# A change to a kernel

A Trainium2 kernel in raw Bass. Each change is traced through the code before it is run; then its result is given, and at the end why.

## The inputs

From the reference program:

~~~python
kernel_name = 'mk_adj_resnorm_d4_adj_r2_0f8e0a'
~~~

The reference program's inputs, by name, type and shape:

~~~text
x: float32 [64, 128, 384]
adj: float32 [64, 128, 128]
L0_gnn_Wq: float32 [384, 384]
L0_gnn_bq: float32 [384]
L0_gnn_Wk: float32 [384, 384]
L0_gnn_bk: float32 [384]
L0_gnn_Wv: float32 [384, 384]
L0_gnn_bv: float32 [384]
L0_gnn_beta: float32 []
L1_gnn_Wl: float32 [2, 384, 384]
L1_gnn_bl: float32 [2, 384]
L1_gnn_Ws: float32 [2, 384, 384]
L1_gnn_bs: float32 [2, 384]
L1_gnn_Wr: float32 [2, 384, 384]
L1_gnn_br: float32 [2, 384]
L1_gnn_ln_w: float32 [2, 384]
L1_gnn_ln_b: float32 [2, 384]
L2_gnn_Wq: float32 [384, 384]
L2_gnn_Wk: float32 [384, 384]
L2_gnn_Wv: float32 [384, 384]
L2_gnn_bv: float32 [384]
L2_gnn_Wo: float32 [384, 384]
L2_gnn_bo: float32 [384]
L3_gnn_W_left: float32 [2, 384, 384]
L3_gnn_W_right: float32 [2, 384, 384]
L3_gnn_W_lin: float32 [2, 384, 384]
L3_gnn_b_lin: float32 [2, 384]
L3_gnn_ln_a: float32 [2, 384]
L3_gnn_ln_b: float32 [2, 384]
~~~

## The kernel

This version passes the check below. Parts that the changes do not touch are left out, as marked.

~~~python
from contextlib import ExitStack
import concourse.bass as bass
from concourse import mybir
F32 = mybir.dt.float32
F32R = mybir.dt.float32r
ALU = mybir.AluOpType
ACT = mybir.ActivationFunctionType
AX_X = mybir.AxisListType.X
P = 128
D = 384
CH = D // P
H = 12
HD = D // H
HC = P // HD
GA, GB = 0, 1
# ... lines 16 to 25 left out
        self.sem, self.per = sem, per
    def at(self, pair, k):
        return pair * self.per + k
def later(pair):
    return not isinstance(pair, int) or pair > 0
# ... lines 31 to 36 left out
def split_matmul(pe, out, terms):
    last = None
    n = len(terms)
    for i, (sh, sl, mh, ml) in enumerate(terms):
        pe.matmul(out, sl, mh, start=(i == 0), stop=False)
        pe.matmul(out, sh, ml, start=False, stop=False)
        last = pe.matmul(out, sh, mh, start=False, stop=(i == n - 1))
    return last
class Core:
# ... lines 46 to 49 left out
        self.psum = ctx.enter_context(nc.psum_tensor("psum", [P, 8, 512], F32))
# ... lines 51 to 76 left out
    def res_of(self, pair, g=None):
        if g is None:
# ... lines 79 to 81 left out
class Stage:
    def __init__(self, core, name, ctx, x_dram, y_dram, next_mats):
# ... lines 84 to 92 left out
        self.y_summed = t("y_summed", 2)
# ... lines 94 to 124 left out
    def outer_stats(self, dve, p, g):
        core = self.core
        dve.wait_ge(self.y_summed.sem, self.y_summed.at(p, g + 1))
# ... lines 128 to 131 left out
    def outer_norm(self, pool, p, g):
# ... lines 133 to 142 left out
        if g == GA:
            if later(p):
# ... lines 145 to 152 left out
    def load_x(self, sp, q):
        if later(q):
            sp.wait_ge(self.in_used.sem, self.in_used.at(q, 0))
        sp.dma_start(self.core.x_in[:, :, :], pair_of(self.x_pairs, q)).then_inc(self.x_loaded.sem, 16)
    def load_residual(self, sp, q):
        if later(q):
            sp.wait_ge(self.res_loaded.sem, self.res_loaded.at(q, 0))
        if later(q - RING + 1):
            sp.wait_ge(self.y_summed.sem, self.y_summed.at(q - RING + 1, 0))
        sp.dma_start(self.core.res_of(q), pair_of(self.x_pairs, q)).then_inc(self.res_loaded.sem, 16)
    def setup_load(self, sp, out, src):
        sp.dma_start(out, src).then_inc(self.setup_loaded, 16)
# ... lines 165 to 169 left out
class AttentionStage(Stage):
    W_Q, W_K, W_V, W_O = range(4)
    def __init__(self, core, name, ctx, x_dram, y_dram, next_mats, adj_pairs, masked, vectors):
        super().__init__(core, name, ctx, x_dram, y_dram, next_mats)
        self.masked = masked
        self.adj_pairs = adj_pairs
        self.vectors = vectors
        self.mats = 3 if masked else 4
# ... lines 178 to 183 left out
        self.qT = sb("qT", [P, CH, 2 * P])
        self.kT = sb("kT", [P, CH, 2 * P])
        self.v = sb("v", [P, 2, H, HD + 1])
        self.scores = sb("scores", [P, 2, H, P])
        self.probs = sb("probs", [P, 2, H, P])
        self.pT = sb("pT", [P, H, P])
        self.neg_max = sb("neg_max", [P, 2, H])
        self.abs_max = sb("abs_max", [P, 2, H])
        self.row_inv = sb("row_inv", [P, 2, H])
        self.row_scale = sb("row_scale", [P, 2, H])
        self.heads_out = sb("heads_out", [P, 2, D])
        self.oT_high = sb("oT_high", [P, CH, P], F32R)
        self.oT_low = sb("oT_low", [P, CH, P], F32R)
        self.q_bias = sb("q_bias", [P, CH])
        self.q_bias_scaled = sb("q_bias_scaled", [P, CH])
        self.k_bias = sb("k_bias", [P, CH])
        self.v_bias = sb("v_bias", [P, D])
        self.o_bias = sb("o_bias", [P, D])
        self.beta = sb("beta", [P, 1])
        self.q_scale = float(HD) ** -0.5 if masked else float(D) ** -0.5
        self.adj_loaded = t("adj_loaded", 16)
        self.edge_step = t("edge_step", 2)
        self.edge_ready = t("edge_ready", 1)
        self.x_biased = t("x_biased", 1)
        self.xT_done = self.in_used = t("xT_done", 2)
        self.q_done = t("q_done", 2)
        self.k_done = t("k_done", 2)
        self.v_done = t("v_done", 2)
        self.scores_done = t("scores_done", 2)
        self.pT_done = t("pT_done", 6)
        self.pv_done = t("pv_done", 2)
        self.oT_done = t("oT_done", 2)
        self.proj_done = t("proj_done", 2)
        self.xT_high_ready = t("xT_high_ready", 2)
        self.q_ready = t("q_ready", 3)
        self.probs_ready = t("probs_ready", 6)
        self.pT_ready = t("pT_ready", 6)
        self.oT_high_ready = t("oT_high_ready", 2)
        self.xT_low_ready = t("xT_low_ready", 2)
        self.k_ready = t("k_ready", 3)
        self.v_ready = t("v_ready", 2)
        self.scores_ready = t("scores_ready", 4)
        self.max_ready = t("max_ready", 4)
        self.absmax_ready = t("absmax_ready", 2)
        self.inv_ready = t("inv_ready", 2)
        self.scale_ready = t("scale_ready", 2)
        self.heads_ready = t("heads_ready", 2)
        self.oT_low_ready = t("oT_low_ready", 2)
        self.bias_scaled = self.sem("bias_scaled")
        self.ones_set = self.sem("ones_set")
    def sync(self, sp):
        core, v = self.core, self.vectors
        last = core.pairs - 1
        self.load_x(sp, 0)
        sp.dma_start(self.adj_in[:, :, :], pair_of(self.adj_pairs, 0)).then_inc(self.adj_loaded.sem, 16)
        self.setup_load(sp, self.v_bias[:, :], row(v["v_bias"]))
        if self.masked:
            self.setup_load(sp, self.q_bias[:, :], v["q_bias"])
            self.setup_load(sp, self.k_bias[:, :], v["k_bias"])
            self.setup_load(sp, self.beta[:, :], row(v["beta"], 1))
        else:
            self.setup_load(sp, self.o_bias[:, :], row(v["o_bias"]))
        if self.next_mats:
            sp.wait_ge(self.low_split, self.mats)
            core.load_raw(sp, self.next_mats)
        def loads(q):
            self.load_x(sp, q)
            if later(q):
                sp.wait_ge(self.edge_ready.sem, self.edge_ready.at(q, 0))
            sp.dma_start(self.adj_in[:, :, :], pair_of(self.adj_pairs, q)).then_inc(self.adj_loaded.sem, 16)
            self.load_residual(sp, q)
        self.load_residual(sp, 0)
        loads(1)
        loads(2)
        self.store(sp, 0)
        with sp.Fori(3, core.pairs) as q:
            loads(q)
            self.store(sp, q - 2)
        self.store(sp, last - 1)
        self.store(sp, last)
        sp.wait_ge(self.y_stored.sem, self.y_stored.at(core.pairs, 0))
    def tensor(self, pe):
        core, ps = self.core, self.core.psum
        wh, wl = core.weight_high, core.weight_low
        xh, xl = self.xT_high, self.xT_low
# ... lines 269 to 320 stand in the diff
            for b in range(3):
                pe.wait_ge(self.pT_ready.sem, self.pT_ready.at(p, 3 * g + b + 1))
                for i in range(4):
                    pos = 4 * b + i
                    h = (pos % CH) * HC + pos // CH
                    mm = pe.matmul(ps[:, bank, h * (HD + 1):(h + 1) * (HD + 1)], self.pT[:, pos, :],
                                   self.v[:, g, h, :], start=True, stop=True)
            mm.then_inc(self.pv_done.sem, 1)
        def transpose_out(p, g, bank):
            pe.wait_ge(self.heads_ready.sem, self.heads_ready.at(p, g + 1))
            for c in range(CH):
                mm = pe.transpose(ps[:, bank, c * P:(c + 1) * P], self.heads_out[:, g, c * P:(c + 1) * P],
                                  core.ident[:, :])
            mm.then_inc(self.oT_done.sem, 1)
        def project_out(p, g, bank):
            pe.wait_ge(self.oT_low_ready.sem, self.oT_low_ready.at(p, g + 1))
            split_matmul(pe, ps[:, bank, 0:D], [
                (self.oT_high[:, c, :], self.oT_low[:, c, :], wh[:, self.W_O, c, :], wl[:, self.W_O, c, :])
                for c in range(CH)]).then_inc(self.proj_done.sem, 1)
        def attend(p, n):
            if n is not None:
# ... lines 342 to 394 stand in the diff
            attend(p, p + 1)
        attend(core.pairs - 1, None)
    def scalar(self, act):
        core, ps = self.core, self.core.psum
        def x_high(n):
            for half, chunks in ((0, slice(0, 2)), (1, slice(2, 3))):
                act.wait_ge(self.xT_done.sem, self.xT_done.at(n, half + 1))
                width = (chunks.stop - chunks.start) * 2 * P
                act.activation(self.xT_high[:, chunks, :].rearrange("p c t -> p (c t)"), ps[:, 6 + half, 0:width],
                               ACT.Copy).then_inc(self.xT_high_ready.sem, 1)
        def q_out(n):
            for m in range(CH):
                act.wait_ge(self.q_done.sem, self.q_done.at(n, 1 if m < 2 else 2))
                src = ps[:, m // 2, (m % 2) * 2 * P:(m % 2) * 2 * P + 2 * P]
                if self.masked:
                    act.activation(self.qT[:, m, :], src, ACT.Identity, scale=self.q_scale,
                                   bias=self.q_bias_scaled[:, m:m + 1]).then_inc(self.q_ready.sem, 1)
                else:
                    act.activation(self.qT[:, m, :], src, ACT.Copy,
                                   scale=self.q_scale).then_inc(self.q_ready.sem, 1)
        def exponentials(p, g):
            for pos in range(H):
                if pos % 6 == 0:
                    act.wait_ge(self.max_ready.sem, self.max_ready.at(p, 2 * g + pos // 6 + 1))
                ins = act.activation(self.probs[:, g, pos, :], self.scores[:, g, pos, :], ACT.Exp,
                                     bias=self.neg_max[:, g, pos:pos + 1])
                if pos % 4 == 3:
                    ins.then_inc(self.probs_ready.sem, 1)
# ... lines 423 to 429 stand in the diff
            act.activation(self.oT_high[:, :, :].rearrange("p c q -> p (c q)"), ps[:, bank, 0:D],
                           ACT.Copy).then_inc(self.oT_high_ready.sem, 1)
        def attend(p, n):
            if n is not None:
# ... lines 434 to 446 stand in the diff
            act.wait_ge(self.bias_scaled, 1)
        q_out(0)
        attend(0, 1)
        with act.Fori(1, core.pairs - 1) as p:
            attend(p, p + 1)
        attend(core.pairs - 1, None)
    def vector(self, dve):
        core, ps = self.core, self.core.psum
        def x_low(n):
            for half, chunks in ((0, slice(0, 2)), (1, slice(2, 3))):
                dve.wait_ge(self.xT_high_ready.sem, self.xT_high_ready.at(n, half + 1))
                width = (chunks.stop - chunks.start) * 2 * P
                flat = "p c t -> p (c t)"
                dve.tensor_tensor(self.xT_low[:, chunks, :].rearrange(flat), ps[:, 6 + half, 0:width],
                                  self.xT_high[:, chunks, :].rearrange(flat).bitcast(F32),
                                  ALU.subtract).then_inc(self.xT_low_ready.sem, 1)
        def k_out(n, banks):
            for m in range(CH):
                dve.wait_ge(self.k_done.sem, self.k_done.at(n, 1 if m < 2 else 2))
                src = ps[:, banks[m // 2], (m % 2) * 2 * P:(m % 2) * 2 * P + 2 * P]
                if self.masked:
                    dve.tensor_scalar(self.kT[:, m, :], src, self.k_bias[:, m:m + 1], None,
                                      ALU.add).then_inc(self.k_ready.sem, 1)
                else:
                    dve.tensor_copy(self.kT[:, m, :], src).then_inc(self.k_ready.sem, 1)
# ... lines 472 to 478 stand in the diff
            if later(p):
                dve.wait_ge(self.pT_done.sem, self.pT_done.at(p, 0))
            dve.wait_ge(self.scores_done.sem, self.scores_done.at(p, g + 1))
# ... lines 482 to 488 stand in the diff
                dve.tensor_reduce(self.neg_max[:, g, 6 * half:6 * half + 6],
                                  self.scores[:, g, 6 * half:6 * half + 6, :], AX_X, ALU.max,
                                  negate=True).then_inc(self.max_ready.sem, 1)
        def largest(p, g):
            dve.wait_ge(self.scores_ready.sem, self.scores_ready.at(p, 2 * g + 2))
            dve.tensor_reduce(self.abs_max[:, g, :], self.scores[:, g, :, :], AX_X, ALU.max,
                              apply_absolute_value=True).then_inc(self.absmax_ready.sem, 1)
        def heads(p, g, bank):
            dve.wait_ge(self.pv_done.sem, self.pv_done.at(p, g + 1))
            out = ps[:, bank, 0:H * (HD + 1)].rearrange("p (h d) -> p h d", d=HD + 1)
            dve.reciprocal(self.row_inv[:, g, :].rearrange("p (h o) -> p h o", o=1),
                           out[:, :, HD:HD + 1]).then_inc(self.inv_ready.sem, 1)
            dve.wait_ge(self.inv_ready.sem, self.inv_ready.at(p, g + 1))
            scale = self.row_inv
            if not self.masked:
                dve.wait_ge(self.absmax_ready.sem, self.absmax_ready.at(p, g + 1))
                dve.scalar_tensor_tensor(
                    out=self.row_scale[:, g, :].rearrange("p (c i) -> p c i", i=HC),
                    in0=self.abs_max[:, g, :].rearrange("p (i c) -> p c i", c=CH), scalar=0.0,
                    in1=self.row_inv[:, g, :].rearrange("p (c i) -> p c i", i=HC),
                    op0=ALU.not_equal, op1=ALU.mult).then_inc(self.scale_ready.sem, 1)
                dve.wait_ge(self.scale_ready.sem, self.scale_ready.at(p, g + 1))
                scale = self.row_scale
            if later(p):
                dve.wait_ge(self.y_summed.sem, self.y_summed.at(p, 0))
            dve.tensor_tensor(self.heads_out[:, g, :].rearrange("p (h d) -> p h d", d=HD), out[:, :, 0:HD],
                              spread(scale[:, g, :], [P, H, HD]), ALU.mult).then_inc(self.heads_ready.sem, 1)
        def o_low(p, g, bank):
            dve.wait_ge(self.oT_high_ready.sem, self.oT_high_ready.at(p, g + 1))
            flat = "p c q -> p (c q)"
            dve.tensor_tensor(self.oT_low[:, :, :].rearrange(flat), ps[:, bank, 0:D],
                              self.oT_high[:, :, :].rearrange(flat).bitcast(F32),
                              ALU.subtract).then_inc(self.oT_low_ready.sem, 1)
        def add_residual(p, g, bank):
            if self.masked:
                dve.wait_ge(self.res_loaded.sem, self.res_loaded.at(p, 16))
            else:
                dve.wait_ge(self.x_biased.sem, self.x_biased.at(p, 1))
            if later(p):
                dve.wait_ge(self.y_ready.sem, self.y_ready.at(p, 0))
            if self.masked:
                dve.wait_ge(self.heads_ready.sem, self.heads_ready.at(p, g + 1))
                block = self.heads_out[:, g, :]
            else:
                dve.wait_ge(self.proj_done.sem, self.proj_done.at(p, g + 1))
                block = ps[:, bank, 0:D]
            dve.tensor_tensor(core.y[:, g, :], block, core.res_of(p, g), ALU.add).then_inc(self.y_summed.sem, 1)
            self.outer_stats(dve, p, g)
        def attend(p, n):
            if n is not None:
# ... lines 539 to 566 stand in the diff
        dve.wait_ge(self.setup_loaded, self.setup_count)
# ... lines 568 to 574 stand in the diff
        attend(0, 1)
        with dve.Fori(1, core.pairs - 1) as p:
            attend(p, p + 1)
        attend(core.pairs - 1, None)
    def gpsimd(self, pool):
        core = self.core
        def bias_x(n):
            pool.wait_ge(self.res_loaded.sem, self.res_loaded.at(n, 16))
            pool.tensor_tensor(core.res_of(n), core.res_of(n), spread(self.o_bias[:, :], [P, 2, D]),
                               ALU.add).then_inc(self.x_biased.sem, 1)
        def edges(n):
            if self.masked:
                pool.wait_ge(core.consts, CONSTS)
                pool.wait_ge(self.adj_loaded.sem, self.adj_loaded.at(n, 16))
                pool.tensor_scalar(self.edge_tmp[:, :, :], self.adj_in[:, :, :], 0.0, NEG, ALU.is_le,
                                   ALU.mult).then_inc(self.edge_step.sem, 1)
                if later(n):
                    pool.wait_ge(self.scores_ready.sem, self.scores_ready.at(n, 0))
                pool.tensor_tensor(self.edge_bias[:, :, :], self.adj_in[:, :, :],
                                   spread(self.beta[:, 0:1], [P, 2, P]), ALU.mult).then_inc(self.edge_step.sem, 1)
                pool.wait_ge(self.edge_step.sem, self.edge_step.at(n, 2))
                pool.tensor_tensor(self.edge_bias[:, :, :], self.edge_bias[:, :, :], self.edge_tmp[:, :, :],
                                   ALU.add).then_inc(self.edge_ready.sem, 1)
            else:
                pool.wait_ge(self.adj_loaded.sem, self.adj_loaded.at(n, 16))
                if later(n):
                    pool.wait_ge(self.scores_ready.sem, self.scores_ready.at(n, 0))
                pool.tensor_tensor(self.edge_bias[:, :, :], self.adj_in[:, :, :], self.adj_in[:, :, :],
                                   ALU.add).then_inc(self.edge_ready.sem, 1)
        pool.memset(self.v[:, :, :, :], 1.0).then_inc(self.ones_set, 1)
        pool.wait_ge(self.setup_loaded, self.setup_count)
        edges(0)
        if not self.masked:
            bias_x(0)
        def around(p):
            edges(p + 1)
            if not self.masked:
                bias_x(p + 1)
            self.outer_norm(pool, p, GA)
            self.outer_norm(pool, p, GB)
        around(0)
        with pool.Fori(1, core.pairs - 1) as p:
            around(p)
        self.outer_norm(pool, core.pairs - 1, GA)
        self.outer_norm(pool, core.pairs - 1, GB)
def run_stage(nc, stage):
    with nc.Block() as block:
        @block.sync
        def _(sp):
            stage.sync(sp)
        @block.gpsimd
        def _(pool):
            stage.gpsimd(pool)
        @block.scalar
        def _(act):
            stage.scalar(act)
        @block.vector
        def _(dve):
            stage.vector(dve)
        @block.tensor
        def _(pe):
            stage.tensor(pe)
    nc.clear_and_free_semaphores(stage.handles)
    nc.all_engine_barrier()
def build_constants(nc, core, w_first):
    with nc.Block() as block:
        @block.gpsimd
        def _(pool):
            pool.memset(core.ident[:, :], 0.0).then_inc(core.consts, 1)
            pool.memset(core.half_neg[:, :], -0.5)
            pool.memset(core.ln_eps[:, :], LN_EPS)
            pool.memset(core.digcn_eps[:, :], DIGCN_EPS)
            pool.memset(core.unbiased[:, :], float(D) / (D - 1))
            pool.memset(core.half_pos[:, :], 0.5).then_inc(core.consts, 1)
            pool.wait_ge(core.consts, 2)
            pool.affine_select(out=core.ident[:, :], in_=core.ident[:, :], compare_op=ALU.not_equal, fill=1.0,
                               base=0, pattern=[[-1, P]], channel_multiplier=1).then_inc(core.consts, 1)
            pool.wait_ge(core.consts, CONSTS)
        @block.sync
        def _(sp):
            core.load_raw(sp, w_first)
class DigcnStage(Stage):
# ... lines 657 to 718 left out
    def sync(self, sp):
# ... lines 720 to 734 left out
        def loads(q):
            self.load_x(sp, q)
            if later(q):
                sp.wait_ge(self.adj_loaded.sem, self.adj_loaded.at(q, 0))
            if later(q - 1):
# ... lines 740 to 752 left out
    def tensor(self, pe):
        core, ps = self.core, self.core.psum
        wh, wl = core.weight_high, core.weight_low
        def transpose_h(s, g, p, free):
            src = core.x_in[:, g, :] if s == 0 else self.h1[:, g, :]
# ... lines 758 to 761 left out
            free()
            for c in range(CH):
                mm = pe.transpose(ps[:, 5 + g, c * P:(c + 1) * P], src[:, c * P:(c + 1) * P], core.ident[:, :])
            mm.then_inc(self.hT_done[s].sem, 1)
        def similarity(s, graphs, p, free):
            free()
            for g in graphs:
                pe.wait_ge(self.hT_ready[s].sem, self.hT_ready[s].at(p, g + 1))
                for c in range(CH):
                    mm = pe.matmul(ps[:, 7, g * P:(g + 1) * P], self.hT[:, g, c, :], self.hT[:, g, c, :],
                                   start=(c == 0), stop=(c == CH - 1))
            mm.then_inc(self.u_done[s].sem, 1)
        def linear(s, g, p, r, free):
            if r == 0:
                pe.wait_ge(self.hT_low_ready[s].sem, self.hT_low_ready[s].at(p, g + 1))
            free(r)
            hh, hl = self.hT_high[:, 2 * s + g, :, :], self.hT_low[:, 2 * s + g, :, :]
            split_matmul(pe, ps[:, r, 0:D], [
                (hh[:, c, :], hl[:, c, :], wh[:, 3 * s + r, c, :], wl[:, 3 * s + r, c, :])
                for c in range(CH)]).then_inc(self.linear_done[s].sem, 1)
        def transpose_delta(s, g, p, free):
            pe.wait_ge(self.delta_ready[s].sem, self.delta_ready[s].at(p, g + 1))
            free()
            pe.transpose(ps[:, 4, 0:P], self.delta[:, 2 * s + g, :], core.ident[:, :]).then_inc(
                self.dT_done[s].sem, 1)
        def context(s, g, p, free):
            pe.wait_ge(self.dT_ready[s].sem, self.dT_ready[s].at(p, g + 1))
            free()
            for r in range(3):
                pe.wait_ge(self.linear_ready[s].sem, self.linear_ready[s].at(p, 3 * g + r + 1))
                mm = pe.matmul(ps[:, 3, 0:D], self.delta_T[:, s, r, :], self.linear[:, s, r, :],
                               start=(r == 0), stop=(r == 2))
            mm.then_inc(self.ctx_done[s].sem, 1)
# ... lines 795 to 812 left out
        def interleaved(p, n):
            more = n is not None
            if more:
                transpose_h(0, GA, n, lambda: pe.wait_ge(self.hT_ready[1].sem, self.hT_ready[1].at(p, 1)))
                transpose_h(0, GB, n, lambda: later(p) and pe.wait_ge(self.hT_ready[1].sem, self.hT_ready[1].at(p, 0)))
# ... lines 818 to 855 left out
    def scalar(self, act):
        core, ps = self.core, self.core.psum
        def h_out(s, g, p, free):
            act.wait_ge(self.hT_done[s].sem, self.hT_done[s].at(p, g + 1))
            free()
# ... lines 861 to 884 left out
        def interleaved(p, n):
            more = n is not None
            if more:
                h_out(0, GA, n, lambda: act.wait_ge(self.hT_low_ready[1].sem, self.hT_low_ready[1].at(p, 1)))
                h_out(0, GB, n, lambda: later(p) and act.wait_ge(self.hT_low_ready[1].sem, self.hT_low_ready[1].at(p, 0)))
# ... lines 890 to 902 left out
    def vector(self, dve):
        core, ps = self.core, self.core.psum
# ... lines 905 to 946 left out
        def add_residual(g, p):
            dve.wait_ge(self.z_ready[1].sem, self.z_ready[1].at(p, g + 1))
            dve.wait_ge(self.res_loaded.sem, self.res_loaded.at(p, 16))
            if later(p):
                dve.wait_ge(self.y_ready.sem, self.y_ready.at(p, 0))
            dve.scalar_tensor_tensor(out=core.y[:, g, :], in0=self.z_out[:, 2 + g, :], scalar=0.0,
                                     in1=core.res_of(p, g),
                                     op0=ALU.max, op1=ALU.add).then_inc(self.y_summed.sem, 1)
            self.outer_stats(dve, p, g)
# ... lines 956 to 974 left out
        def interleaved(p, n):
            more = n is not None
# ... lines 977 to 995 left out
            add_residual(GA, p)
# ... lines 997 to 1014 left out
            add_residual(GB, p)
# ... lines 1016 to 1022 left out
    def gpsimd(self, pool):
# ... lines 1024 to 1069 left out
        def interleaved(p, n):
            more = n is not None
# ... lines 1072 to 1093 left out
class GraphAttentionStage(Stage):
# ... lines 1095 to 1166 left out
    def sync(self, sp):
# ... lines 1168 to 1181 left out
        def loads(q):
            self.load_x(sp, q)
            if later(q):
                sp.wait_ge(self.edge_ready.sem, self.edge_ready.at(q, 0))
            load_adjT(q)
            if later(q):
                sp.wait_ge(self.adj_loaded.sem, self.adj_loaded.at(q, 0))
            if later(q - 1):
# ... lines 1190 to 1202 left out
    def tensor(self, pe):
        core, ps = self.core, self.core.psum
        wh, wl = core.weight_high, core.weight_low
        LEFT, LIN = 0, 2
        def transpose_h(s, p, bank):
            src = [core.x_in[:, g, :] if s == 0 else self.h1[:, g, :] for g in (GA, GB)]
            for c in range(CH):
                for g in (GA, GB):
# ... lines 1211 to 1213 left out
                    mm = pe.transpose(ps[:, bank + c // 2, at:at + P], src[g][:, c * P:(c + 1) * P],
                                      core.ident[:, :])
                if c >= 1:
                    mm.then_inc(self.hT_done[s].sem, 1)
        def left_right(s, p, m):
            hh, hl = self.hT_high[:, s, :, :], self.hT_low[:, s, :, :]
            cols = slice(m * P, (m + 1) * P)
            for side in range(2):
                w = 3 * s + LEFT + side
                mm = split_matmul(pe, ps[:, m, side * 2 * P:(side + 1) * 2 * P], [
                    (wh[:, w, c, cols], wl[:, w, c, cols], hh[:, c, :], hl[:, c, :]) for c in range(CH)])
            mm.then_inc(self.m_done[s].sem, 1)
        def linear(s, p, g):
            w = 3 * s + LIN
            tok = slice(g * P, (g + 1) * P)
            split_matmul(pe, ps[:, 4 + g, 0:D], [
                (self.hT_high[:, s, c, tok], self.hT_low[:, s, c, tok], wh[:, w, c, :], wl[:, w, c, :])
                for c in range(CH)]).then_inc(self.linear_done[s].sem, 1)
        def scores(s, p):
            pe.wait_ge(self.m_low_ready[s].sem, self.m_low_ready[s].at(p, 3))
            for g in (GA, GB):
                tok = slice(g * P, (g + 1) * P)
                mm = split_matmul(pe, ps[:, 3, g * 2 * P:(g + 1) * 2 * P], [
# ... lines 1237 to 1239 left out
            mm.then_inc(self.u_done[s].sem, 1)
        def transpose_delta(s, p, bank):
            pe.wait_ge(self.delta_ready[s].sem, self.delta_ready[s].at(p, 2))
            for g in (GA, GB):
                mm = pe.transpose(ps[:, bank, g * P:(g + 1) * P], self.delta[:, s, g, :], core.ident[:, :])
            mm.then_inc(self.dT_done[s].sem, 1)
# ... lines 1246 to 1250 left out
        def interleaved(q, p):
            one, two = q is not None, p is not None
            if one:
                pe.wait_ge(self.x_loaded.sem, self.x_loaded.at(q, 16))
                if two:
                    if later(p):
# ... lines 1257 to 1259 left out
                if two:
                    if later(p):
                        pe.wait_ge(self.dT_ready[1].sem, self.dT_ready[1].at(p, 0))
                left_right(0, q, 2)
                if two:
                    if later(p):
# ... lines 1266 to 1270 left out
            if one:
# ... lines 1272 to 1274 left out
                if two:
                    if later(p):
# ... lines 1277 to 1311 left out
    def scalar(self, act):
        core, ps = self.core, self.core.psum
        M_ORDER = (2, 0, 1)
        def h_high(s, p, bank):
            for half, chunks in ((0, slice(0, 2)), (1, slice(2, 3))):
                act.wait_ge(self.hT_done[s].sem, self.hT_done[s].at(p, half + 1))
                width = (chunks.stop - chunks.start) * 2 * P
                act.activation(self.hT_high[:, s, chunks, :].rearrange("p c t -> p (c t)"),
                               ps[:, bank + half, 0:width], ACT.Copy).then_inc(self.hT_high_ready[s].sem, 1)
# ... lines 1321 to 1337 left out
        def interleaved(q, p):
            one, two = q is not None, p is not None
# ... lines 1340 to 1367 left out
    def vector(self, dve):
        core, ps = self.core, self.core.psum
        M_ORDER = (2, 0, 1)
        def h_low(s, p, bank):
            for half, chunks in ((0, slice(0, 2)), (1, slice(2, 3))):
                dve.wait_ge(self.hT_high_ready[s].sem, self.hT_high_ready[s].at(p, half + 1))
                width = (chunks.stop - chunks.start) * 2 * P
                flat = "p c t -> p (c t)"
                dve.tensor_tensor(self.hT_low[:, s, chunks, :].rearrange(flat), ps[:, bank + half, 0:width],
# ... lines 1377 to 1435 left out
        def add_residual(p, g):
            dve.wait_ge(self.z_ready[1].sem, self.z_ready[1].at(p, g + 1))
            dve.wait_ge(self.res_loaded.sem, self.res_loaded.at(p, 16))
            if later(p):
                dve.wait_ge(self.y_ready.sem, self.y_ready.at(p, 0))
            dve.scalar_tensor_tensor(out=core.y[:, g, :], in0=self.z_out[:, 1, g, :], scalar=0.0,
                                     in1=core.res_of(p, g),
                                     op0=ALU.max, op1=ALU.add).then_inc(self.y_summed.sem, 1)
            self.outer_stats(dve, p, g)
        def interleaved(q, p, r):
            one, two, rest = q is not None, p is not None, r is not None
# ... lines 1447 to 1465 left out
            if rest:
                add_residual(r, GA)
# ... lines 1468 to 1475 left out
            if rest:
                add_residual(r, GB)
# ... lines 1478 to 1495 left out
    def gpsimd(self, pool):
        core = self.core
        def edges(q):
            pool.wait_ge(self.adj_loaded.sem, self.adj_loaded.at(q, 16))
            pool.wait_ge(self.adjT_loaded.sem, self.adjT_loaded.at(q, 16))
            for side in range(2):
                if side == 0:
                    src = self.adj[:, bass.ds(q % 2, 1), :, :].rearrange("p o g j -> p (o g) j")
                else:
                    src = self.adj_T[:, :, :]
                dst = self.edge[:, bass.ds(q % 2, 1), :, side, :]
                dst = dst.rearrange("p o g j -> p (o g) j") if len(dst.shape) == 4 else dst
                pool.tensor_tensor(dst, src, spread(self.mask[:, side, :], [P, 2, P]),
# ... lines 1509 to 1532 left out
        def interleaved(q, p, r):
            one, two, rest = q is not None, p is not None, r is not None
# ... lines 1535 to 1616 left out
~~~

## The check

Each version is built for the chip and then run in the instruction-level simulator with its race detector on. The run must end, and the outputs must be finite and agree with the reference within bounds. A version can fail by a data race, a semaphore race, a deadlock, NaN or inf, wrong values, a read of memory that it has not written, or a refusal by the build. The simulator fills memory that was never written with NaN and refuses most reads of bytes that still belong to an earlier tile. The race detector takes semaphore waits and drains, with what follows from them, as order. Queue order serves between TensorE's matmuls and transposes, except in the row-tile case below; on another engine it does not order a compute instruction's write after an earlier compute instruction's read, whatever the distance. It also counts as data races, when nothing orders them, two engines on one PSUM bank and 32-partition quadrant, reads included; two matmuls from different row tiles of one tiling mode into one bank and quadrant; and two Pool instructions in which different Q7 cores both read or both write the same 16 partitions, the cores being counted from each operand's start partition. A wait on an engine's compute instruction covers its earlier compute instructions. Most reads of SBUF or PSUM bytes last written under another tensor's name are refused, padding included.

## Change 1, to the kernel above

~~~diff
--- before.py
+++ after.py
@@ -269,52 +269,47 @@
         def transpose_x(n, p):
             pe.wait_ge(self.x_loaded.sem, self.x_loaded.at(n, 16))
             if p is not None:
-                if later(n):
-                    pe.wait_ge(self.k_ready.sem, self.k_ready.at(n, 0))
+                pe.wait_ge(self.k_ready.sem, self.k_ready.at(n, 0))
                 if later(p):
                     pe.wait_ge(self.heads_ready.sem, self.heads_ready.at(p, 0))
-                if not self.masked:
-                    if later(p):
-                        pe.wait_ge(self.oT_low_ready.sem, self.oT_low_ready.at(p, 0))
+                if not self.masked and later(p):
+                    pe.wait_ge(self.y_summed.sem, self.y_summed.at(p, 0))
             for c in range(CH):
                 for g in (GA, GB):
                     mm = pe.transpose(ps[:, 6 + c // 2, (c % 2) * 2 * P + g * P:(c % 2) * 2 * P + g * P + P],
                                       core.x_in[:, g, c * P:(c + 1) * P], core.ident[:, :])
                 if c >= 1:
                     mm.then_inc(self.xT_done.sem, 1)
-        def project_qk(n, w, banks, done, free):
+        def project_qk(n, w, banks, done):
             pe.wait_ge(self.xT_low_ready.sem, self.xT_low_ready.at(n, 2))
             for m in range(CH):
                 bank = banks[m // 2]
-                if m != 1 and free is not None:
-                    free(m // 2)
                 out = ps[:, bank, (m % 2) * 2 * P:(m % 2) * 2 * P + 2 * P]
                 mm = split_matmul(pe, out, [
                     (wh[:, w, c, m * P:(m + 1) * P], wl[:, w, c, m * P:(m + 1) * P], xh[:, c, :], xl[:, c, :])
                     for c in range(CH)])
                 if m != 0:
                     mm.then_inc(done.sem, 1)
-        def project_v(n, g, free):
-            free()
-            split_matmul(pe, ps[:, 0, 0:D], [
+        def project_v(n, g):
+            split_matmul(pe, ps[:, 4, 0:D], [
                 (xh[:, c, g * P:(g + 1) * P], xl[:, c, g * P:(g + 1) * P], wh[:, self.W_V, c, :],
                  wl[:, self.W_V, c, :]) for c in range(CH)]).then_inc(self.v_done.sem, 1)
         def head_scores(p, g):
             for c in range(CH):
                 for i in range(HC):
                     rows = slice(i * HD, (i + 1) * HD)
-                    mm = pe.matmul(ps[:, 4 * g + i, c * P:(c + 1) * P], self.qT[rows, c, g * P:(g + 1) * P],
+                    mm = pe.matmul(ps[:, i, c * P:(c + 1) * P], self.qT[rows, c, g * P:(g + 1) * P],
                                    self.kT[rows, c, g * P:(g + 1) * P], start=True, stop=True)
             mm.then_inc(self.scores_done.sem, 1)
         def transpose_probs(p, g):
             for b in range(3):
                 pe.wait_ge(self.probs_ready.sem, self.probs_ready.at(p, 3 * g + b + 1))
                 if g == GA:
-                    pe.wait_ge(self.scores_ready.sem, self.scores_ready.at(p, 2 if b < 2 else 3))
+                    pe.wait_ge(self.scores_ready.sem, self.scores_ready.at(p, 3 if b < 2 else 4))
                 else:
                     pe.wait_ge(self.pT_ready.sem, self.pT_ready.at(p, b + 1))
                 for i in range(4):
-                    mm = pe.transpose(ps[:, 2 + b, i * P:(i + 1) * P], self.probs[:, g, 4 * b + i, :],
+                    mm = pe.transpose(ps[:, b, i * P:(i + 1) * P], self.probs[:, g, 4 * b + i, :],
                                       core.ident[:, :])
                 mm.then_inc(self.pT_done.sem, 1)
         def heads_product(p, g, bank):
@@ -342,53 +337,52 @@
                 transpose_x(n, p)
             pe.wait_ge(self.q_ready.sem, self.q_ready.at(p, 3))
             pe.wait_ge(self.k_ready.sem, self.k_ready.at(p, 3))
-            pe.wait_ge(self.v_ready.sem, self.v_ready.at(p, 2))
             if later(p):
                 pe.wait_ge(self.pT_ready.sem, self.pT_ready.at(p, 0))
-            if not self.masked:
-                if later(p):
-                    pe.wait_ge(self.oT_low_ready.sem, self.oT_low_ready.at(p, 0))
+                pe.wait_ge(self.heads_ready.sem, self.heads_ready.at(p, 0))
+            if not self.masked and later(p):
+                pe.wait_ge(self.oT_low_ready.sem, self.oT_low_ready.at(p, 0))
             head_scores(p, GA)
-            if later(p):
-                pe.wait_ge(self.heads_ready.sem, self.heads_ready.at(p, 0))
-            if not self.masked:
-                if later(p):
-                    pe.wait_ge(self.y_summed.sem, self.y_summed.at(p, 0))
+            pe.wait_ge(self.v_ready.sem, self.v_ready.at(p, 2))
+            if not self.masked and later(p):
+                pe.wait_ge(self.y_summed.sem, self.y_summed.at(p, 0))
             if n is not None:
-                pe.wait_ge(self.xT_low_ready.sem, self.xT_low_ready.at(n, 2))
+                project_qk(n, self.W_Q, (4, 5), self.q_done)
+            pe.wait_ge(self.scores_ready.sem, self.scores_ready.at(p, 2))
             head_scores(p, GB)
             if n is not None:
-                project_qk(n, self.W_Q, (0, 1), self.q_done,
-                           lambda half: pe.wait_ge(self.scores_ready.sem, self.scores_ready.at(p, 1)))
+                project_qk(n, self.W_K, (6, 7), self.k_done)
             transpose_probs(p, GA)
+            heads_product(p, GA, 3)
             if n is not None:
-                project_qk(n, self.W_K, (5, 6), self.k_done,
-                           lambda half: pe.wait_ge(self.scores_ready.sem, self.scores_ready.at(p, 3 + half)))
-            pe.wait_ge(self.scores_ready.sem, self.scores_ready.at(p, 4))
-            heads_product(p, GA, 7)
+                pe.wait_ge(self.q_ready.sem, self.q_ready.at(n, 2))
+                project_v(n, GA)
             transpose_probs(p, GB)
-            if n is not None:
-                project_v(n, GA, lambda: pe.wait_ge(self.q_ready.sem, self.q_ready.at(n, 2)))
-                pe.wait_ge(self.q_ready.sem, self.q_ready.at(n, 3))
             if not self.masked:
-                transpose_out(p, GA, 1)
+                if n is not None:
+                    pe.wait_ge(self.q_ready.sem, self.q_ready.at(n, 3))
+                transpose_out(p, GA, 5)
             if n is not None:
                 pe.wait_ge(self.k_ready.sem, self.k_ready.at(n, 2))
-            heads_product(p, GB, 5)
+            heads_product(p, GB, 6)
+            if n is not None:
+                pe.wait_ge(self.v_ready.sem, self.v_ready.at(n, 1))
+                project_v(n, GB)
             if not self.masked:
-                project_out(p, GA, 4)
-                transpose_out(p, GB, 7)
-            if n is not None:
-                project_v(n, GB, lambda: pe.wait_ge(self.v_ready.sem, self.v_ready.at(n, 1)))
-            if not self.masked:
+                if n is not None:
+                    pe.wait_ge(self.k_ready.sem, self.k_ready.at(n, 3))
+                project_out(p, GA, 7)
+                transpose_out(p, GB, 3)
                 project_out(p, GB, 5)
         pe.wait_ge(core.consts, CONSTS)
         transpose_x(0, None)
         pe.wait_ge(self.low_split, self.mats)
-        project_qk(0, self.W_Q, (0, 1), self.q_done, None)
-        project_qk(0, self.W_K, (4, 5), self.k_done, None)
-        project_v(0, GA, lambda: pe.wait_ge(self.q_ready.sem, self.q_ready.at(0, 2)))
-        project_v(0, GB, lambda: pe.wait_ge(self.v_ready.sem, self.v_ready.at(0, 1)))
+        project_qk(0, self.W_Q, (4, 5), self.q_done)
+        project_qk(0, self.W_K, (6, 7), self.k_done)
+        pe.wait_ge(self.q_ready.sem, self.q_ready.at(0, 2))
+        project_v(0, GA)
+        pe.wait_ge(self.v_ready.sem, self.v_ready.at(0, 1))
+        project_v(0, GB)
         pe.wait_ge(self.ones_set, 1)
         attend(0, 1)
         with pe.Fori(1, core.pairs - 1) as p:
@@ -423,7 +417,7 @@
         def pT_out(p, g):
             for b in range(3):
                 act.wait_ge(self.pT_done.sem, self.pT_done.at(p, 3 * g + b + 1))
-                act.activation(self.pT[:, 4 * b:4 * b + 4, :].rearrange("p h q -> p (h q)"), ps[:, 2 + b, :],
+                act.activation(self.pT[:, 4 * b:4 * b + 4, :].rearrange("p h q -> p (h q)"), ps[:, b, :],
                                ACT.Copy).then_inc(self.pT_ready.sem, 1)
         def o_high(p, g, bank):
             act.wait_ge(self.oT_done.sem, self.oT_done.at(p, g + 1))
@@ -434,13 +428,14 @@
                 x_high(n)
             exponentials(p, GA)
             if n is not None:
+                act.wait_ge(self.scores_done.sem, self.scores_done.at(p, 2))
                 q_out(n)
             pT_out(p, GA)
             exponentials(p, GB)
             pT_out(p, GB)
             if not self.masked:
-                o_high(p, GA, 1)
-                o_high(p, GB, 7)
+                o_high(p, GA, 5)
+                o_high(p, GB, 3)
         self.split_high(act, self.mats)
         x_high(0)
         if self.masked:
@@ -472,7 +467,7 @@
         def v_out(n, g):
             dve.wait_ge(self.v_done.sem, self.v_done.at(n, g + 1))
             heads = "p (h d) -> p h d"
-            dve.tensor_tensor(self.v[:, g, :, 0:HD], ps[:, 0, 0:D].rearrange(heads, d=HD),
+            dve.tensor_tensor(self.v[:, g, :, 0:HD], ps[:, 4, 0:D].rearrange(heads, d=HD),
                               self.v_bias[:, :].rearrange(heads, d=HD), ALU.add).then_inc(self.v_ready.sem, 1)
         def biased_scores(p, g):
             dve.wait_ge(self.edge_ready.sem, self.edge_ready.at(p, 1))
@@ -482,7 +477,7 @@
             for half in range(2):
                 dve.tensor_tensor(
                     self.scores[:, g, 6 * half:6 * half + 6, :].rearrange("p (b c) k -> p b c k", b=2),
-                    ps[:, 4 * g + 2 * half:4 * g + 2 * half + 2, 0:D].rearrange("p b (c k) -> p b c k", c=CH),
+                    ps[:, 2 * half:2 * half + 2, 0:D].rearrange("p b (c k) -> p b c k", c=CH),
                     spread(self.edge_bias[:, g, :], [P, 2, CH, P]), ALU.add).then_inc(self.scores_ready.sem, 1)
             for half in range(2):
                 dve.wait_ge(self.scores_ready.sem, self.scores_ready.at(p, 2 * g + half + 1))
@@ -539,28 +534,26 @@
                 x_low(n)
             biased_scores(p, GA)
             biased_scores(p, GB)
+            if n is not None:
+                k_out(n, (6, 7))
             if not self.masked:
                 largest(p, GA)
-                largest(p, GB)
-            if n is not None:
-                k_out(n, (5, 6))
-            heads(p, GA, 7)
+            heads(p, GA, 3)
             if self.masked:
                 add_residual(p, GA, None)
             if n is not None:
                 v_out(n, GA)
             if not self.masked:
-                o_low(p, GA, 1)
-            heads(p, GB, 5)
+                o_low(p, GA, 5)
+                largest(p, GB)
+            heads(p, GB, 6)
+            if n is not None:
+                v_out(n, GB)
             if self.masked:
                 add_residual(p, GB, None)
-                if n is not None:
-                    v_out(n, GB)
             else:
-                add_residual(p, GA, 4)
-                o_low(p, GB, 7)
-                if n is not None:
-                    v_out(n, GB)
+                add_residual(p, GA, 7)
+                o_low(p, GB, 3)
                 add_residual(p, GB, 5)
         self.split_low(dve, self.mats)
         x_low(0)
@@ -568,7 +561,7 @@
         if self.masked:
             dve.tensor_scalar(self.q_bias_scaled[:, :], self.q_bias[:, :], self.q_scale, None,
                               ALU.mult).then_inc(self.bias_scaled, 1)
-        k_out(0, (4, 5))
+        k_out(0, (6, 7))
         dve.wait_ge(self.ones_set, 1)
         v_out(0, GA)
         v_out(0, GB)
~~~

### Trace

1. Hunks in order.
 - PE `transpose_x`: banks 6 and 7. The `k_ready` wait loses its guard, and the `oT_low_ready` wait becomes `y_summed.at(p, 0)`.
 - `project_qk`: the `free` callback goes. `project_v`: bank 0 becomes 4, no callback. `head_scores`: bank `4*g+i` becomes `i`. `transpose_probs`: banks 2–4 become 0–2, `scores_ready` 2/3 becomes 3/4.
 - PE `attend`: Q into (4,5) between the two `head_scores`; K into (6,7); heads in 3 and 6; `transpose_out` in 5 and 3; `project_out` in 7 and 5.
 - PE prologue: same banks, with explicit waits before each `project_v`.
 - ACT: `pT_out` bank `b`; `attend` gains a `scores_done.at(p, 2)` wait before `q_out`; `o_high` banks 5 and 3.
 - DVE: `v_out` bank 4; `biased_scores` banks 0–3; `k_out` moves before `largest`; `largest(GB)` moves after `o_low(GA)`; heads 3/6, residual 7/5; prologue `k_out` (6,7).

2. `transpose_x(n)` writes banks 6 and 7. Earlier users are K of pair p, read by `k_out` (`k_ready.at(n, 0)` = 3n, all three reads per pair); heads GB of p-1 in bank 6 (`heads_ready.at(p, 0)` = 2p); and `project_out(p-1, GA)` in bank 7, read by `add_residual` (`y_summed.at(p, 0)` = 2p). First trip n=1, p=0 waits for 3, supplied by `k_out(0, (6, 7))`, which DVE issues before `attend(0, 1)`. The call `transpose_x(0, None)` skips these waits on unused banks. All users are covered.

3. Does the stronger `y_summed` wait close a cycle? In attend(p) it needs DVE's pair p-1 tail, whose `proj_done` comes from PE work issued in attend(p-1). That tail also needs `x_biased(p-1)` and `y_ready.at(p-1, 0)`, which Pool supplies from earlier pairs. On SP, `loads(3)` needs `xT_done` = 6, from `transpose_x(2)` in attend(1), which needs only pair 0's sums; `store(0)` precedes `loads(3)`. The bodies of `store` and `outer_norm` are partly left out, but the printed chain always points to earlier pairs.

4. `head_scores(p, GA)` into banks 0–3. Banks 0–2 last held `transpose_probs(p-1, GB)`, read by ACT: `pT_ready.at(p, 0)` = 6p. Bank 3 held the GA product of p-1 (`heads_ready` 2p) and `transpose_out(p-1, GB)`, read by `o_high` and then `o_low` (`oT_low_ready` 2p; `o_low` itself waits for `oT_high_ready`). The four row tiles i go to separate banks i, so two row tiles never share a bank, which the Trainium skill's PSUM page names as a collision. The earlier full-array writes there have finished, since their readers are waited for.

5. Q projection into (4,5), issued before `head_scores(GB)`. Bank 4: V of pair p is read, `v_ready.at(p, 2)`. Bank 5: old Q m=2 is read (`q_ready.at(p, 3)` earlier); `transpose_out(p-1, GA)` is covered by `oT_low_ready` and `project_out(p-1, GB)` by `y_summed.at(p, 0)`. `xT_low_ready.at(n, 2)` inside `project_qk` orders the operands.

 Could `q_out(n)` overwrite `qT` while `head_scores(p, GB)` still reads it? `q_done` now comes too early to prevent that, but the added `act.wait_ge(self.scores_done.sem, self.scores_done.at(p, 2))` is signalled by the last GB score matmul. Matmuls complete in program order, so the reads are over.

6. `head_scores(p, GB)` reuses banks 0–3. `scores_ready.at(p, 2)` = 4p+2 means both GA halves were read. DVE reaches these after `x_low(n)`, which needs only `transpose_x(n)` and ACT's `x_high(n)`, both earlier. ACT's new wait comes after `exponentials(p, GA)`, which needs GA maxima from DVE. PE needs only `scores_ready` for GB and nothing from ACT past `x_high`. No circle forms.

7. K into (6,7): the bank contents are x transposes, read by `x_high` and `x_low`; `xT_low_ready.at(n, 2)` covers both. `kT` is overwritten by `k_out(n)` after `k_done(n)`, later on PE than both score groups of p.

8. `transpose_probs(GA)`: b=0,1 wait 4p+3, which is GB half 0, banks 0 and 1 read; b=2 waits 4p+4, banks 2 and 3 read. That last wait also frees bank 3 for `heads_product(p, GA, 3)`. GB transposes wait `pT_ready.at(p, b + 1)` for the same bank b. The single `pT` buffer: `pT_out(GB)` waits on GB's `pT_done`, later on PE than the GA product. The product reads `v`, with `v_ready.at(p, 2)` already waited.

9. `project_v(n, GA)` in bank 4 waits `q_ready.at(n, 2)`: m=0,1 live in bank 4. ACT may still read m=2 in bank 5, a different bank. `v_out(n, GA)` overwrites `v[:, GA]` after `v_done`, later than the GA product on PE. GB waits `v_ready.at(n, 1)` and follows `heads_product(p, GB, 6)`, so both bank and `v[:, GB]` are safe.

10. Output phase. `transpose_out(GA, 5)` waits `q_ready.at(n, 3)` (m=2 read). `heads_product(GB, 6)` waits `k_ready.at(n, 2)` (m=0,1 in bank 6 read). `project_out(GA, 7)` waits `k_ready.at(n, 3)`. `transpose_out(GB, 3)` waits `heads_ready.at(p, 2)`, so GA's read of bank 3 is done. `project_out(GB, 5)` waits `oT_low_ready.at(p, 2)`, past both GA reads of bank 5. `oT_high` is rewritten only after `oT_done` 2, later on PE than `project_out(GA)`; `oT_low` follows `oT_high_ready` 2.

11. DVE order against PE: `heads(GA)`, `v_out(n, GA)`, `o_low(GA)`, `largest(GB)`, `heads(GB)`, `v_out(n, GB)`, `add_residual(GA)`, `o_low(GB)`, `add_residual(GB)`. `o_low(GA)` needs ACT past `pT_out(GB)`, which needs PE's GB transposes, issued without any wait on `o_low`. `v_out(n, GB)` needs `project_v(GB)`, whose only DVE wait is `v_out(n, GA)`, earlier. `add_residual(GA)` needs `project_out(GA)`, which needs `o_low(GA)`, earlier. `o_low(GB)` needs `transpose_out(GB)`, also released by then.

12. Same-engine hazards from the moved `largest(GB)`: its read of `scores[GB]` precedes the next pair's DVE write, and DVE queue order alone does not count. `heads(p, GB)` waits `absmax_ready.at(p, 2)` on DVE, closing it. `heads(GA)` needs only value 1, from `largest(GA)`. `abs_max` reads end before `scale_ready`, which DVE waits on.

13. Last pair, n None: bank 6 for GB heads is free by `k_ready.at(p, 3)` and `heads_ready.at(p, 0)`; bank 5 by `q_ready.at(p, 3)` and `y_summed.at(p, 0)`; bank 7 by `k_ready` and `y_summed`. In a masked stage banks 5 and 7 have no output users. Bank 3's product ends before next pair through `heads_ready`.

14. Prologue: K(0) in (6,7) follows `xT_low_ready` 2; V GA waits `q_ready` 2 and V GB waits `v_ready` 1. ACT issues `q_out(0)` and DVE issues `v_out(0, GA)` in time. Readers and writers agree on every bank: Q 4/5, K 6/7, V 4, probabilities 0–2, heads 3/6, transposes 5/3, projections 7/5. Shapes are unchanged; 396 columns fit a bank.

15. Forecast: a pass. The riskiest new access is `q_out(n)` overwriting `qT` now that Q projection precedes the GB scores; the added `scores_done.at(p, 2)` wait closes it. Remaining doubt lies in left-out helper bodies.

Verdict before the run: it passes the check (chance of passing: 93 in 100).

### Result

The version read memory that it had not written, or went out of bounds.

~~~text
RuntimeError: Attempt to read data for psum tensor psum (id: 1) accessed memory that's uninitialized
~~~

## Trying a fix

The message reports a read of unwritten data in the PSUM tensor `psum`; it names no bank. `q_out` still takes `src` from `ps[:, m // 2, ...]`, banks 0, 0, 1 for m = 0, 1, 2, while the change sends both Q projections to `(4, 5)`. In the prologue PE writes Q to 4 and 5, K to 6 and 7, V to 4, and x transposes to 6 and 7. After `q_done` reaches 1, `q_out(0)` reads bank 0, which no printed prologue instruction has written; the first `head_scores` itself waits for `q_ready` 3. Step 14 wrongly lets Q readers and writers agree. The reader must follow the move: bank `4 + m // 2`. Moving Q back would undo the change and break its frees. The stage's other printed readers, `x_high`, `x_low`, `k_out`, `v_out`, `biased_scores`, `pT_out`, `heads`, `o_high`, `o_low` and `add_residual`, match their writers.

~~~diff
--- before.py
+++ after.py
@@ -400,5 +400,5 @@
             for m in range(CH):
                 act.wait_ge(self.q_done.sem, self.q_done.at(n, 1 if m < 2 else 2))
-                src = ps[:, m // 2, (m % 2) * 2 * P:(m % 2) * 2 * P + 2 * P]
+                src = ps[:, 4 + m // 2, (m % 2) * 2 * P:(m % 2) * 2 * P + 2 * P]
                 if self.masked:
                     act.activation(self.qT[:, m, :], src, ACT.Identity, scale=self.q_scale,
~~~

The three reads now fall on banks 4, 4 and 5, the columns that `project_qk` wrote before each `q_done` count. The existing frees fit those banks: `project_v` waits for `q_ready` 2 before bank 4, and `transpose_out` for `q_ready` 3 before bank 5. No wait or count changes, so no new cycle arises. The early stop may have hidden a later race, and left-out helper bodies keep some doubt; a pass is likely. Chance of passing: 92 in 100.

The patched version passed the check.

The run confirms the one-line patch: `q_out` now reads banks 4 and 5, where PE writes Q, and the check passes. The patch cures the fault, adds no wait and gives up no part of the change. The printed code shows no other place to mend. The run does not identify which `q_out` read the message reported, and the patched version was not run on a chip.

## Why change 1 failed

The rule comes from the check: a version can fail by a read of memory that it has not written. Before the change `project_qk` wrote Q to `(0, 1)`, the banks that `q_out` reads, so waiting for `q_done` was enough.

A chip would be harmed. The Trainium skill's PSUM page says that nothing resets the data within a process, so `qT` would be built from leftover contents instead of the projection (not run). In `attend`, bank 0 would hold GB scores or transposed probabilities, and those transposes are not ordered against this read.

The trace in hindsight. Step 14 took the writer's banks from the diff and assumed that the reader matched. The diff alters `v_out`, `pT_out`, `biased_scores` and the `k_out` arguments, but has no hunk for `q_out`, which is printed just outside the hunks.

The same assumption spoils steps 5, 9, 10 and 13, which use `q_ready` as proof that banks 4 or 5 had been read; `q_ready` then followed reads of banks 0 and 1. Step 4 omitted `q_out` from the users of those banks, and step 8 missed that `transpose_probs` could write bank 0 while `q_out(n)` reads it.

Step 15 named `q_out(n)` as the riskiest access but looked only at its `qT` destination, never at its source. Its doubt about left-out helpers was misplaced. In the patched version the reader is in banks 4 and 5, so those steps' argument about Q then holds.

To carry over. When a change moves a matmul result to other PSUM banks, evaluate the bank expression in each consumer, including consumers the diff leaves untouched, before using that consumer's semaphore as proof that a bank is free.
